# A change to a kernel

A Trainium2 kernel in raw Bass for eight cores. Each change is traced through the code before it is run; then its result is given, and at the end why.

## The inputs

From the reference program:

~~~python
kernel_name = 'mk_seq_postln_d1_jaxref_1024_d92851'
def setup_inputs(seed: int = 0):
    np.random.seed(seed)
    _w = jnp.asarray
    def _L0_attn_setup():
        import jax, jax.numpy as jnp
        import numpy as np
        import math
        D_MODEL = 1024
        N_HEADS = 16
        D_K = D_MODEL // N_HEADS
        MAX_REL = 32
        key = jax.random.key(seed)
        ks = jax.random.split(key, 8)
        B, S = (8, 1024)
        x = jax.random.normal(ks[0], (B, S, D_MODEL), dtype=jnp.float32)
        scale = 1.0 / math.sqrt(D_MODEL)
        Wq = jax.random.normal(ks[1], (D_MODEL, D_MODEL), dtype=jnp.float32) * scale
        Wk = jax.random.normal(ks[2], (D_MODEL, D_MODEL), dtype=jnp.float32) * scale
        Wv = jax.random.normal(ks[3], (D_MODEL, D_MODEL), dtype=jnp.float32) * scale
        Wo = jax.random.normal(ks[4], (D_MODEL, D_MODEL), dtype=jnp.float32) * scale
        b_o = jnp.zeros((D_MODEL,), dtype=jnp.float32)
        rel_k_emb = jax.random.normal(ks[5], (2 * MAX_REL + 1, D_K), dtype=jnp.float32) * 0.02
        rel_v_emb = jax.random.normal(ks[6], (2 * MAX_REL + 1, D_K), dtype=jnp.float32) * 0.02
        return {'x': x, 'Wq': Wq, 'Wk': Wk, 'Wv': Wv, 'Wo': Wo, 'b_o': b_o, 'rel_k_emb': rel_k_emb, 'rel_v_emb': rel_v_emb}
    _L0_attn_in = _L0_attn_setup()
    def _L0_ffn_setup():
        import jax, jax.numpy as jnp
        import numpy as np
        B, S, D_MODEL, D_HIDDEN = (4, 2048, 1024, 4096)
        def act_quant(x):
            scale = 127.0 / jnp.clip(jnp.max(jnp.abs(x), axis=-1, keepdims=True), 1e-05)
            return jnp.clip(jnp.round(x * scale), -128, 127) / scale
        def weight_quant(w):
            scale = 1.0 / jnp.clip(jnp.mean(jnp.abs(w)), 1e-05)
            return jnp.clip(jnp.round(w * scale), -1, 1) / scale
        def bit_linear(x, w):
            xq = x + jax.lax.stop_gradient(act_quant(x) - x)
            wq = w + jax.lax.stop_gradient(weight_quant(w) - w)
            return jnp.einsum('bsd,hd->bsh', xq, wq)
        def depthwise_conv1d(x_bcl, w, b):
            y = jax.lax.conv_general_dilated(x_bcl, w, window_strides=(1,), padding=[(1, 1)], dimension_numbers=('NCH', 'OIH', 'NCH'), feature_group_count=x_bcl.shape[1])
            return y + b[None, :, None]
        key = jax.random.key(seed)
        ks = jax.random.split(key, 5)
        lim1 = 1.0 / np.sqrt(D_MODEL)
        lim2 = 1.0 / np.sqrt(D_HIDDEN)
        limc = 1.0 / np.sqrt(3.0)
        return {'x': jax.random.normal(ks[0], (B, S, D_MODEL), dtype=jnp.float32), 'w1': jax.random.uniform(ks[1], (D_HIDDEN, D_MODEL), jnp.float32, -lim1, lim1), 'conv_w': jax.random.uniform(ks[2], (D_HIDDEN, 1, 3), jnp.float32, -limc, limc), 'conv_b': jax.random.uniform(ks[3], (D_HIDDEN,), jnp.float32, -limc, limc), 'w2': jax.random.uniform(ks[4], (D_MODEL, D_HIDDEN), jnp.float32, -lim2, lim2)}
    _L0_ffn_in = _L0_ffn_setup()
    _d = {
        "L0_attn_x": _L0_attn_in["x"],
        "L0_attn_Wq": _L0_attn_in["Wq"],
        "L0_attn_Wk": _L0_attn_in["Wk"],
        "L0_attn_Wv": _L0_attn_in["Wv"],
        "L0_attn_Wo": _L0_attn_in["Wo"],
        "L0_attn_b_o": _L0_attn_in["b_o"],
        "L0_attn_rel_k_emb": _L0_attn_in["rel_k_emb"],
        "L0_attn_rel_v_emb": _L0_attn_in["rel_v_emb"],
        "L0_ffn_w1": _L0_ffn_in["w1"],
        "L0_ffn_conv_w": _L0_ffn_in["conv_w"],
        "L0_ffn_conv_b": _L0_ffn_in["conv_b"],
        "L0_ffn_w2": _L0_ffn_in["w2"],
    }
    _x0 = _d["L0_attn_x"]
    _d["L0_attn_x"] = jax.random.normal(jax.random.fold_in(jax.random.key(seed), 1), (8, 2048, 1024), dtype=_x0.dtype)
    del _x0
    return _d
~~~

## The kernel

This version passes the check below. Parts that the changes do not touch are left out, as marked.

~~~python
import numpy as np
import concourse.bass as bass
import concourse.mybir as mybir
from contextlib import ExitStack
from concourse.bass_utils import run_bass_kernel_spmd
F32 = mybir.dt.float32
BF16 = mybir.dt.bfloat16
FP8 = mybir.dt.float8e4
AF = mybir.ActivationFunctionType
ALU = mybir.AluOpType
AX = mybir.AxisListType.X
RND_C = 1.5 * 2 ** 23
LOW = -3.0e38
S, D, H, DH = 2048, 1024, 16, 4096
NT, KC, HC = S // 128, D // 128, DH // 128
NPAIR = 32
# ... lines 17 to 19 left out
WIN = 192
CW = WIN + 96
CPAD = 8 * CW + 96
# ... lines 23 to 28 left out
class Prog:
# ... lines 30 to 47 left out
        self.w2_in = dt("w2_in", [DH, D], F32, kind="ExternalInput")
# ... lines 49 to 56 left out
    def _sbuf(self):
        nc = self.nc
        arena = nc.alloc_sbuf_tensor("arena", [128, SB_BYTES], mybir.dt.uint8)
        base = nc.lookup_mloc(arena).addr
        top = [base]
        def at(name, cols, dtype, alias=None, rows=128):
            n = (cols * mybir.dt.size(dtype) + 31) & ~31
            off = top[0] if alias is None else alias
            if alias is None:
                top[0] += n
            return nc.alloc_sbuf_tensor_at(name, [rows, cols], dtype, offset=off)
        o_kt, o_qt, o_vh, o_vl, o_a = (base + 32768 * i for i in range(5))
        o_w = o_a + 65536
        top[0] = o_w
        self.kt = at("kt", 8 * S, BF16, o_kt)
        self.qt = at("qt", 8 * S, BF16, o_qt)
# ... lines 73 to 78 left out
        K = 1024
        self.pt = at("pt", NPT * 1024, BF16, o_a)
        self.pw = at("pw", 8 * WIN, BF16, o_a + 12 * K)
        self.ut = at("ut", 2 * 1024, BF16, o_a + 15 * K)
        self.mrow = at("mrow", 2 * 512, BF16, o_a + 19 * K)
        self.mcol = at("mcol", 512, BF16, o_a + 21 * K)
        self.rec = at("rec", 512, F32, o_a + 22 * K)
# ... lines 86 to 92 stand in the diff
        self.bob = at("bob", D, F32, o_w)
        self.wo = at("wo", KC * D, BF16, o_a + 32 * K)
# ... lines 95 to 97 left out
        self.xq2 = at("xq2", HC * 512, BF16, o_qt)
        self.xqt = at("xqt", KC * S, BF16, o_vh)
        self.h2 = at("h2", HC * 512, F32, o_a)
# ... lines 101 to 110 stand in the diff
        self.rkt = at("rkt", 65, F32, o_qt + 640)
        self.rvd_st = at("rvd_st", 64, F32, o_qt + 928)
        self.ident = at("ident", 128, BF16)
        self.identf = at("identf", 128, F32)
        self.gk = at("gk", WIN, BF16)
# ... lines 116 to 122 stand in the diff
        self.epsc = at("epsc", 1, F32)
        self.n2s = at("n2s", 16, F32)
        self.wsum = at("wsum", 64, F32)
        self.sw = at("sw", 10, F32)
        self.st = at("st", 2 * 22, F32, nc.lookup_mloc(self.gk).addr)
# ... lines 128 to 130 left out
    def _psum(self):
# ... lines 132 to 134 left out
        self.psm = nc.alloc_psum_tensor("psm", [128, 512], F32)
# ... lines 136 to 139 left out
    def _count(self):
        self.ej, n = {}, 0
        for i in range(4):
            self.ej["F", 0, i] = n
            n += 1
# ... lines 145 to 156 stand in the diff
            if 1 <= a <= NPAIR and s == 2:
                self.ej["M", a - 1, 0] = n
# ... lines 159 to 162 left out
    def rbank(self, j):
        return self.bank(j % 3)
    def ebank(self, j):
        return self.bank(3 + j % 3)
    def window(self, t):
        return (32 if t == 0 else 0), (160 if t == NT - 1 else WIN)
# ... lines 169 to 193 left out
    def dve_consts(self, e):
# ... lines 195 to 202 left out
        e.memset(self.rvd[:, 64:128], 0.0)
        e.memset(self.sel[1][:, :], 1.0)
# ... lines 205 to 217 stand in the diff
        e.tensor_scalar(self.gk[:, 128:191], self.rkt[:, 1:64], self.rkt[:, 64:65], None, ALU.subtract)
        e.tensor_sub(self.dmix[96:128, :], self.rv64[96:128, :], self.rv0[96:128, :])
# ... lines 220 to 287 left out
    def act_proj(self, e):
        s = self.sem
        for i in range(0, ABS_AT, 2):
            e.wait_ge(s["proj_ps"], i + 1)
            e.activation(self.proj_dst(i), self.bank(i % 8), AF.Copy,
                         scale=1.0 if i < 32 else 0.125).then_inc(s["proj_act"], 1)
# ... lines 294 to 305 left out
    def load_w(self, e, i, sem):
# ... lines 307 to 310 left out
        else:
            hc = i - 32
            e.dma_start(out=o, in_=self.w2_in[hc * 128:(hc + 1) * 128, :]).then_inc(sem, 16)
    def dve_proj(self, e):
# ... lines 315 to 324 left out
        for i in range(64, 96):
            tt, hf = (i - 64) // 2, i % 2
# ... lines 327 to 335 left out
    def pe_rel(self, e, pr, i):
        s = self.sem
        j = self.ej["F", pr, i]
        if j >= 3:
            e.wait_ge(s["e_done"], j - 2)
        hs = slice(i // 2 * 64, i // 2 * 64 + 64)
        for k in range(2):
            q = self.q0(pr) + (i % 2 * 2 + k) * 128
# ... lines 344 to 405 stand in the diff
        j = self.ej["W", pr, i]
        hs = slice(hp * 64, hp * 64 + 64)
        e.wait_ge(s["e_done"], j - 2)
        for k in range(2):
# ... lines 410 to 427 stand in the diff
        m.then_inc(s["e_ps"], 1)
    def pe_av(self, e, pr, u):
        s = self.sem
        e.wait_ge(s["e_done"], self.ej["S", pr, u] + 2)
# ... lines 432 to 435 left out
        for kind, c0, c1 in self.kinds(pr // 8, u):
# ... lines 437 to 443 left out
        for hp in range(2):
# ... lines 445 to 449 left out
        for hp in range(2):
# ... lines 451 to 456 left out
    def pe_attention(self, e):
# ... lines 458 to 463 left out
        for i in range(4):
            self.pe_rel(e, 0, i)
# ... lines 466 to 479 stand in the diff
                j = self.ej["ws", 0, 0]
                e.wait_ge(s["e_done"], j - 2)
                e.wait_ge(s["w_sc"], 1)
                e.matmul(self.ebank(j)[:, 0:2], self.onesf[:, :], self.sw[:, 6:8],
                         start=True, stop=True).then_inc(s["e_ps"], 1)
# ... lines 485 to 491 left out
    def act_rel(self, e, pr, i):
        s = self.sem
        j = self.ej["F", pr, i]
        e.wait_ge(s["e_ps"], j + 1)
        if pr >= 2 and i == 0:
            e.wait_ge(s["f_out"], 32 * (pr - 1))
        o = ((pr % 2) * 8 + 2 * i) * WIN
        e.activation(self.fbuf[:, o:o + 2 * WIN], self.ebank(j)[:, 0:2 * WIN], AF.Copy).then_inc(s["e_done"], 1)
    def act_exp(self, e, pr, u, hp):
# ... lines 501 to 506 left out
        e.activation(self.pt[:, o:o + 512], self.ebank(j), AF.Exp).then_inc(s["e_done"], 1)
    def act_window(self, e, pr, i):
        s = self.sem
        j, hp = self.ej["W", pr, i], i // 2
# ... lines 511 to 520 stand in the diff
        e.wait_ge(s["e_ps"], j + 1)
        if pr >= 2:
            e.wait_ge(s["av"], pr - 1)
        o = pr % 2 * 512
        e.activation(self.mrow[:, o:o + 512], self.ebank(j), AF.Copy).then_inc(s["e_done"], 1)
# ... lines 526 to 531 left out
    def act_inv(self, e, pr):
        s = self.sem
        e.wait_ge(s["ln"], 2 * pr + 1)
        e.activation(self.rec[:, :], self.rec[:, :], AF.Exp, scale=-1.0).then_inc(s["ln"], 1)
    def act_attention(self, e):
        s = self.sem
        e.wait_ge(s["proj_dve"], 96 - ABS_AT // 2)
        for i in range(4):
            self.act_rel(e, 0, i)
# ... lines 541 to 546 stand in the diff
                self.act_ln(e, b - 1)
            if 0 <= b < NPAIR:
# ... lines 549 to 556 stand in the diff
                self.act_mrow(e, a - 1)
            if T == WS_AT + 2:
                j = self.ej["ws", 0, 0]
                e.wait_ge(s["e_ps"], j + 1)
                e.activation(self.sw[:, 8:10], self.ebank(j)[:, 0:2], AF.Copy).then_inc(s["e_done"], 1)
    def mxcol(self, pr, hp, tl, c):
        return ((pr % 2 * 2 + hp) * 4 + tl) * 6 + c
    def dve_max(self, e, T):
        s = self.sem
        pr, st = divmod(T, 16)
        tl, c = divmod(st, 4)
        g = pr // 8
        edge = 128 * (4 * g + tl) - 32
        for hp in range(2):
# ... lines 571 to 577 left out
            if k < 512:
                n = o + c + (2 if tl == 0 else 1) if k == 0 else o + g + 1
                r = e.reduce_max(self.mx[:, n:n + 1], b[:, k:512], axis=AX)
# ... lines 581 to 595 stand in the diff
        e.tensor_add(far, far, dl).then_inc(s["m"], 1)
        if pr:
            e.wait_ge(s["e_ps"], self.ej["M", pr - 1, 0] + 1)
        e.tensor_copy(col(2), dl.rearrange("p (h t) -> p h t", t=4)).then_inc(s["m"], 1)
# ... lines 600 to 609 stand in the diff
        e.wait_ge(s["ln"], 2 * pr + 2)
        q = self.q0(pr)
        e.tensor_mul(self.qt[:, q:q + 512], self.psc[:, :], self.rec[:, :]).then_inc(s["nrm"], 1)
    def dve_attention(self, e):
# ... lines 614 to 620 left out
        e.memset(self.pw[:, :], 0.0).then_inc(s["a_set"], 1)
        e.wait_ge(s["a_set"], 1)
        for T in range(NSTEP + 2):
            a, st = divmod(T, 16)
            b, u = divmod(T - LAG, 16)
# ... lines 626 to 636 stand in the diff
            if u == 1 and b >= 1:
                self.dve_normalise(e, b - 1)
# ... lines 639 to 643 left out
            if T == WS_AT:
                e.wait_ge(s["w_abs"], 64)
                e.reduce_sum(self.sw[:, 6:8], self.wsum[:, :].rearrange("p (a c) -> p a c", c=32),
                             axis=AX).then_inc(s["w_sc"], 1)
# ... lines 648 to 698 left out
        for hp in range(2):
# ... lines 700 to 726 left out
        for hp in range(2):
# ... lines 728 to 844 left out
    def act_norm1(self, e):
        s = self.sem
        for i in range(NT + 1):
# ... lines 848 to 854 left out
            if i >= 1:
# ... lines 856 to 859 left out
                e.activation(self.qtmp[:, (i - 1) % 2 * D: (i - 1) % 2 * D + D], self.xr[(i - 1) % 5][:, :], AF.Identity,
                             bias=self.rndc[:, :], scale=self.st1(i - 1, 19)).then_inc(s["qt1"], 1)
    def f1bank(self, f):
        return (self.pss[0][:, 0:512], self.pss[0][:, 512:1024], self.pss[1][:, 0:512])[f % 3]
    def f2bank(self, tl):
        return (self.pss[1][:, 512:1024], self.pss[2][:, 0:512], self.pss[2][:, 512:1024], self.psc[:, :])[tl]
# ... lines 866 to 872 left out
    def sp_ffn(self, e):
# ... lines 874 to 880 left out
        for b in range(4):
            for tl in range(4):
                r = b * 512 + tl * 128
                if b:
                    e.wait_ge(s["out%d" % tl], 16 * b)
                e.dma_start(out=self.y[:, tl * D:(tl + 1) * D],
                            in_=self.x1_d[r:r + 128, :]).then_inc(s["y_in%d" % tl], 16)
            for q in range(8 * b + 3, 8 * b + 11):
                if q < 32:
# ... lines 890 to 896 stand in the diff
            e.wait_ge(s["out%d" % tl], 64)
    def pe_f1(self, e, f):
        s = self.sem
        b, hc = f // HC, f % HC
        if f >= 3:
            e.wait_ge(s["cv"], 2 * (f - 2))
        for kc in range(KC):
            m = e.matmul(self.f1bank(f), self.w1q[:, kc * DH + hc * 128: kc * DH + hc * 128 + 128],
# ... lines 905 to 928 stand in the diff
            e.wait_ge(s["hl_pre"], 2)
        for tl in range(4):
# ... lines 931 to 960 stand in the diff
        s = self.sem
        b, hc = f // HC, f % HC
        e.wait_ge(s["f1"], f + 1)
        if b:
# ... lines 965 to 1034 stand in the diff
        k = 4 * b
        e.reduce_max(q2[:, 0:4], self.psm[:, :].rearrange("p (t c) -> p t c", c=128), axis=AX).then_inc(s["s2"], 1)
        e.wait_ge(s["s2"], k + 1)
        e.tensor_scalar(q2[:, 4:8], q2[:, 0:4], 1e-5, None, ALU.max).then_inc(s["s2"], 1)
        e.wait_ge(s["s2"], k + 2)
        e.reciprocal(q2[:, 8:12], q2[:, 4:8])
        e.tensor_scalar(self.a2[b % 2], q2[:, 4:8], self.sw[:, 5:6], None, ALU.mult).then_inc(s["s2"], 1)
        e.wait_ge(s["s2"], k + 3)
# ... lines 1043 to 1096 stand in the diff
        e.wait_ge(s["cwb_in"], 32)
        cwj = [bass.AP(self.cw, tap * HC, [[3 * HC, 128], [1, HC], [0, 3]]) for tap in (0, 2)]
        ps = self.psm[:, 0:HC * 6].rearrange("p (c t a) -> p c t a", t=3, a=2)
        hal = self.hal[:, :].rearrange("p (c t a) -> p c t a", t=3, a=2)
        for a in range(2):
            e.tensor_mul(hal[:, :, :, a], ps[:, :, :, a], cwj[a]).then_inc(s["hl_pre"], 1)
# ... lines 1103 to 1133 stand in the diff
        self.a2 = [self.q2[:, 12:16], self.q2[:, 16:20]]
        with ExitStack() as ctx:
# ... lines 1136 to 1174 left out
def kernel(L0_attn_x, L0_attn_Wq, L0_attn_Wk, L0_attn_Wv, L0_attn_Wo, L0_attn_b_o,
# ... lines 1176 to 1180 left out
    cw = np.asarray(L0_ffn_conv_w, f).reshape(HC, 128, 3)
# ... lines 1182 to 1202 left out
~~~

## The check

Each version is built for the chip and then run in the instruction-level simulator with its race detector on. The run must end, and the outputs must be finite and agree with the reference within bounds. A version can fail by a data race, a semaphore race, a deadlock, NaN or inf, wrong values, a read of memory that it has not written, or a refusal by the build. The simulator fills memory that was never written with NaN and refuses most reads of bytes that still belong to an earlier tile.

## Change 1, to the kernel above

~~~diff
--- before.py
+++ after.py
@@ -86,7 +86,7 @@
         self.fbuf = at("fbuf", 2 * 8 * WIN, BF16, o_a + 53 * K)
         self.cb = [at("cb%d" % i, CPAD, BF16, o_a + o * K) for i, o in enumerate((24, 59, 48))]
         self.mx = at("mx", 2 * 48, F32, o_a + 29 * K)
-        self.m8 = at("m8", 24, F32, o_a + 29 * K + 384)
+        self.m8 = at("m8", 32, F32, o_a + 29 * K + 384)
         self.onesf = at("onesf", 128, F32, o_a + 29 * K + 512)
         self.xr = [at("xr%d" % i, D, F32, o) for i, o in enumerate(
             (o_w + 4 * K, o_w + 8 * K, o_a, o_a + 4 * K, o_a + 8 * K))]
@@ -101,10 +101,13 @@
         self.w2s = at("w2s", 3 * 4096, FP8, o_vl)
         self.y = at("y", 4 * D, F32, o_vl + 12 * K)
         self.acc2 = at("acc2", 2 * 512, F32, o_vl + 28 * K)
+        self.habs = at("habs", 2048, F32, o_w + 4 * K)
         self.s2c = at("s2c", 4 * 128, F32, o_w)
         self.hal = at("hal", HC * 6, F32, o_w + 2048)
         self.cw = at("cw", 3 * HC, F32, o_w + 2816)
         self.cbi = at("cbi", HC, F32, o_w + 3200)
+        self.st2 = at("st2", 4 * 12, F32, o_w + 3328)
+        self.neg2 = at("neg2", 4, F32, o_w + 3520)
         self.wst = at("wst", 3 * 1024, F32)
         self.w16 = at("w16", 3 * 2048, BF16, o_w)
         self.zrow = at("zrow", 320, BF16, o_qt)
@@ -116,7 +119,6 @@
         self.rvd = at("rvd", 128, BF16)
         self.dmix = at("dmix", 64, BF16)
         self.sel = [at("sel%d" % i, 128, BF16) for i in range(3)]
-        self.selw = at("selw", WIN, BF16)
         self.onesb = at("onesb", 64, BF16)
         self.rv64 = at("rv64", 64, F32)
         self.rv0 = at("rv0", 64, F32)
@@ -145,12 +147,12 @@
         for T in range(NSTEP):
             a, s = divmod(T, 16)
             b, u = divmod(T - LAG, 16)
+            if a + 1 < NPAIR and s < 4:
+                self.ej["F", a + 1, s] = n
+                n += 1
             if 0 <= b < NPAIR:
                 self.ej["S", b, u] = n
                 n += 2
-            if a + 1 < NPAIR and s < 4:
-                self.ej["F", a + 1, s] = n
-                n += 1
             if 0 <= b < NPAIR and u < 4:
                 self.ej["W", b, u] = n
                 n += 1
@@ -205,13 +207,11 @@
         e.memset(self.sel[2][:, 0:96], 1.0)
         e.memset(self.sel[2][:, 96:128], 0.0)
         e.memset(self.dmix[:, :], 0.0)
-        e.memset(self.selw[:, :], 0.0)
         e.memset(self.sel[0][:, :], 0.0).then_inc(s["c_set"], 1)
         e.wait_ge(s["c_set"], 2)
         for r in (0, 64):
             e.memset(self.sel[2][r:r + 2, 96:128], 1.0)
             e.memset(self.sel[0][r:r + 2, :], 1.0)
-            e.memset(self.selw[r:r + 2, :], 1.0)
         e.wait_ge(s["c_in"], 16 * 5)
         e.tensor_scalar(self.gk[:, 0:128], bass.AP(self.rkt, 0, [[65, 128], [0, 128]]),
                         self.rkt[:, 64:65], None, ALU.subtract)
@@ -344,62 +344,76 @@
             m = e.matmul(self.ebank(j)[:, k * WIN:(k + 1) * WIN], self.qt[hs, q:q + 128], self.gk[hs, :],
                          start=(k == 0), stop=(k == 1))
         m.then_inc(s["e_ps"], 1)
-    def pe_first(self, e, T):
-        s = self.sem
+    def band_part(self, T):
         pr, st = divmod(T, 16)
         tl, c = divmod(st, 4)
         t = (pr // 8) * 4 + tl
         w0, w1 = self.window(t)
-        base = 128 * t - 32
-        a, b = max(base + w0, 512 * c), min(base + w1, 512 * c + 512)
-        if st == 0:
-            e.wait_ge(s["c_skew%d" % (pr % 3)], 32 * (pr // 3 + 1))
-        last = [None, None]
+        return max(128 * t - 32 + w0, 512 * c), min(128 * t - 32 + w1, 512 * c + 512)
+    def pe_first(self, e, T):
+        s = self.sem
+        pr, st = divmod(T, 16)
+        tl, c = divmod(st, 4)
+        t = (pr // 8) * 4 + tl
+        a, b = self.band_part(T)
         for hp in range(2):
             j = 2 * T + hp
             if j >= 3:
                 e.wait_ge(s["mx"], j - 2)
             hs = slice(hp * 64, hp * 64 + 64)
             p = (pr % 8) * S
-            last[hp] = e.matmul(self.rbank(j), self.qt[hs, p + t * 128: p + t * 128 + 128],
-                                self.kt[hs, p + c * 512: p + c * 512 + 512], start=True, stop=a >= b)
-        if a < b:
-            for hp in range(2):
-                cb = 96 + (hp * 4 + tl) * CW + a - base
-                last[hp] = e.matmul(self.rbank(2 * T + hp)[:, a - 512 * c: b - 512 * c], self.ident[:, :],
-                                    self.cb[pr % 3][:, cb: cb + b - a], start=False, stop=True)
+            m = e.matmul(self.rbank(j), self.qt[hs, p + t * 128: p + t * 128 + 128],
+                         self.kt[hs, p + c * 512: p + c * 512 + 512], start=True, stop=a >= b)
+            if a >= b:
+                m.then_inc(s["r_ps"], 1)
+    def pe_first_band(self, e, T):
+        s = self.sem
+        pr, st = divmod(T, 16)
+        tl, c = divmod(st, 4)
+        a, b = self.band_part(T)
+        if a >= b:
+            return
+        base = 128 * ((pr // 8) * 4 + tl) - 32
+        e.wait_ge(s["c_skew%d" % (pr % 3)], 32 * (pr // 3 + 1))
         for hp in range(2):
-            last[hp].then_inc(s["r_ps"], 1)
+            cb = 96 + (hp * 4 + tl) * CW + a - base
+            e.matmul(self.rbank(2 * T + hp)[:, a - 512 * c: b - 512 * c], self.ident[:, :],
+                     self.cb[pr % 3][:, cb: cb + b - a], start=False, stop=True).then_inc(s["r_ps"], 1)
+    def near(self, pr, u):
+        return [tl for tl in range(4) if abs(u - (pr // 8) * 4 - tl) <= 1]
     def pe_second(self, e, pr, u):
         s = self.sem
         g, p = pr // 8, (pr % 8) * S
         j = self.ej["S", pr, u]
         q = self.q0(pr)
-        last = [None, None]
+        near = self.near(pr, u)
         for hp in range(2):
             if j + hp >= 3:
                 e.wait_ge(s["e_done"], j + hp - 2)
             hs = slice(hp * 64, hp * 64 + 64)
             e.matmul(self.ebank(j + hp), self.kt[hs, p + u * 128: p + u * 128 + 128],
                      self.qt[hs, q:q + 512], start=True, stop=False)
-        for tl in range(4):
-            d = u - 4 * g - tl
-            if abs(d) > 1:
-                continue
-            for hp in range(2):
-                cb = (hp * 4 + tl) * CW + 128 * (d + 1)
-                e.matmul(self.ebank(j + hp)[:, tl * 128:tl * 128 + 128],
-                         self.cb[pr % 3][:, cb:cb + 128], self.ident[:, :], start=False, stop=False)
         if u == 0:
             e.wait_ge(s["e_done"], self.ej["M", pr, 0] + 1)
         for kind, c0, c1 in self.kinds(g, u):
             for hp in range(2):
                 r = slice(hp * 64, hp * 64 + 64)
                 o = pr % 2 * 512
-                last[hp] = e.matmul(self.ebank(j + hp)[:, c0:c1], self.sel[kind][r, :],
-                                    self.mrow[r, o + c0:o + c1], start=False, stop=(c1 == 512))
+                m = e.matmul(self.ebank(j + hp)[:, c0:c1], self.sel[kind][r, :],
+                             self.mrow[r, o + c0:o + c1], start=False, stop=(not near and c1 == 512))
+                if not near and c1 == 512:
+                    m.then_inc(s["e_ps"], 1)
+    def pe_second_band(self, e, pr, u):
+        s = self.sem
+        j = self.ej["S", pr, u]
+        near = self.near(pr, u)
         for hp in range(2):
-            last[hp].then_inc(s["e_ps"], 1)
+            for tl in near:
+                cb = (hp * 4 + tl) * CW + 128 * (u - (pr // 8) * 4 - tl + 1)
+                m = e.matmul(self.ebank(j + hp)[:, tl * 128:tl * 128 + 128],
+                             self.cb[pr % 3][:, cb:cb + 128], self.ident[:, :], start=False, stop=(tl == near[-1]))
+            if near:
+                m.then_inc(s["e_ps"], 1)
     def pe_window(self, e, pr, i):
         s = self.sem
         hp = i // 2
@@ -410,18 +424,28 @@
             tl = i % 2 * 2 + k
             t = (pr // 8) * 4 + tl
             w0, w1 = self.window(t)
-            o = self.ebank(j)[:, k * WIN + w0:k * WIN + w1]
             q, kb = self.q0(pr) + tl * 128, (pr % 8) * S + 128 * t - 32
-            cb, mr = 96 + (hp * 4 + tl) * CW, pr % 2 * 512 + tl * 128
-            e.matmul(o, self.qt[hs, q:q + 128], self.kt[hs, kb + w0:kb + w1], start=True, stop=False)
-            e.matmul(o, self.ident[:, :], self.cb[pr % 3][:, cb + w0:cb + w1], start=False, stop=False)
-            m = e.matmul(o, self.mrow[hs, mr:mr + 128], self.selw[hs, 0:w1 - w0], start=False, stop=True)
+            e.matmul(self.ebank(j)[:, k * WIN + w0:k * WIN + w1], self.qt[hs, q:q + 128],
+                     self.kt[hs, kb + w0:kb + w1], start=(k == 0), stop=False)
+    def pe_window_band(self, e, pr, i):
+        s = self.sem
+        j = self.ej["W", pr, i]
+        w = [self.window((pr // 8) * 4 + i % 2 * 2 + k) for k in range(2)]
+        if w[0] == w[1]:
+            m = e.matmul(self.ebank(j)[:, 0:2 * WIN].rearrange("p (a c) -> p a c", c=WIN), self.ident[:, :],
+                         bass.AP(self.cb[pr % 3], 96 + 2 * i * CW, [[CPAD, 128], [CW, 2], [1, WIN]]),
+                         start=False, stop=True)
+        else:
+            for k in range(2):
+                cb = 96 + (2 * i + k) * CW
+                m = e.matmul(self.ebank(j)[:, k * WIN + w[k][0]:k * WIN + w[k][1]], self.ident[:, :],
+                             self.cb[pr % 3][:, cb + w[k][0]:cb + w[k][1]], start=False, stop=(k == 1))
         m.then_inc(s["e_ps"], 1)
     def pe_mrow(self, e, pr):
         s = self.sem
         j = self.ej["M", pr, 0]
         e.wait_ge(s["e_done"], j - 2)
-        e.wait_ge(s["m"], 7 * (pr + 1))
+        e.wait_ge(s["m"], 8 * (pr + 1))
         for tl in range(4):
             m = e.matmul(self.ebank(j)[:, tl * 128:tl * 128 + 128], self.mcol[:, tl * 128:tl * 128 + 128],
                          self.ident[:, :], start=True, stop=True)
@@ -466,14 +490,20 @@
         for T in range(NSTEP + 1):
             a, st = divmod(T, 16)
             b, u = divmod(T - LAG, 16)
+            if a + 1 < NPAIR and st < 4:
+                self.pe_rel(e, a + 1, st)
             if 0 <= b < NPAIR:
                 self.pe_second(e, b, u)
             if a < NPAIR:
                 self.pe_first(e, T)
-            if a + 1 < NPAIR and st < 4:
-                self.pe_rel(e, a + 1, st)
             if 0 <= b < NPAIR and u < 4:
                 self.pe_window(e, b, u)
+            if 0 <= b < NPAIR:
+                self.pe_second_band(e, b, u)
+            if a < NPAIR:
+                self.pe_first_band(e, T)
+            if 0 <= b < NPAIR and u < 4:
+                self.pe_window_band(e, b, u)
             if 1 <= a <= NPAIR and st == 2:
                 self.pe_mrow(e, a - 1)
             if T == WS_AT + 2:
@@ -511,10 +541,12 @@
         e.wait_ge(s["e_ps"], j + 1)
         if i % 2 == 0:
             e.wait_ge(s["u_out%d" % hp], 16 * pr)
-        t = (pr // 8) * 4 + i % 2 * 2
-        c0, c1 = self.window(t)[0], WIN + self.window(t + 1)[1]
-        o = 2 * i * WIN
-        e.activation(self.pw[:, o + c0:o + c1], self.ebank(j)[:, c0:c1], AF.Exp).then_inc(s["e_done"], 1)
+        for k in range(2):
+            n = 2 * i + k
+            w0, w1 = self.window((pr // 8) * 4 + n % 4)
+            a = e.activation(self.pw[:, n * WIN + w0:n * WIN + w1], self.ebank(j)[:, k * WIN + w0:k * WIN + w1],
+                             AF.Exp, bias=self.m8[:, 24 + n:25 + n])
+        a.then_inc(s["e_done"], 1)
     def act_mrow(self, e, pr):
         s = self.sem
         j = self.ej["M", pr, 0]
@@ -541,6 +573,8 @@
         for T in range(NSTEP + 2):
             a, st = divmod(T, 16)
             b, u = divmod(T - LAG, 16)
+            if a + 1 < NPAIR and st < 4:
+                self.act_rel(e, a + 1, st)
             if 0 <= b < NPAIR:
                 self.act_exp(e, b, u, 0)
             if u == 1 and b >= 1:
@@ -549,8 +583,6 @@
                 self.act_exp(e, b, u, 1)
             if u == 1 and b >= 1:
                 self.act_inv(e, b - 1)
-            if a + 1 < NPAIR and st < 4:
-                self.act_rel(e, a + 1, st)
             if 0 <= b < NPAIR and u < 4:
                 self.act_window(e, b, u)
             if 1 <= a <= NPAIR and st == 2:
@@ -581,15 +613,15 @@
             r.then_inc(s["mx"], 1)
     def dve_rowmax(self, e, pr):
         s, g = self.sem, pr // 8
-        k = 7 * pr
-        far, near, m = (self.m8[:, 8 * i:8 * i + 8] for i in range(3))
+        k = 8 * pr
+        far, near, m, neg = (self.m8[:, 8 * i:8 * i + 8] for i in range(4))
         mx = self.mx[:, pr % 2 * 48:pr % 2 * 48 + 48].rearrange("p (t c) -> p t c", c=6)
         dl = bass.AP(self.cb[pr % 3], 96, [[CPAD, 128], [CW, 8]])
         def col(i):
             return bass.AP(self.mcol, i, [[512, 128], [64, 2], [128, 4]])
         e.wait_ge(s["mx"], 32 * (pr + 1))
         if pr:
-            e.wait_ge(s["m"], 7 * pr)
+            e.wait_ge(s["m"], 8 * pr)
         e.reduce_max(far, mx[:, :, 0:g + 1], axis=AX).then_inc(s["m"], 1)
         e.reduce_max(near, mx[:, :, g + 1:6], axis=AX).then_inc(s["m"], 1)
         e.wait_ge(s["m"], k + 1)
@@ -600,10 +632,12 @@
         e.wait_ge(s["m"], k + 3)
         e.tensor_max(m, far, near).then_inc(s["m"], 1)
         e.wait_ge(s["m"], k + 5)
+        if pr:
+            e.wait_ge(s["e_done"], self.ej["W", pr - 1, 3] + 1)
+        e.tensor_scalar(neg, m, -1.0, None, ALU.mult).then_inc(s["m"], 1)
         e.tensor_scalar(col(0), m.rearrange("p (h t) -> p h t", t=4), -1.0, None, ALU.mult).then_inc(s["m"], 1)
-        e.wait_ge(s["m"], k + 6)
-        e.scalar_tensor_tensor(col(1), m.rearrange("p (h t) -> p h t", t=4), -1.0, col(0), ALU.mult,
-                               ALU.subtract).then_inc(s["m"], 1)
+        e.wait_ge(s["m"], k + 7)
+        e.tensor_sub(col(1), neg.rearrange("p (h t) -> p h t", t=4), col(0)).then_inc(s["m"], 1)
     def dve_normalise(self, e, pr):
         s = self.sem
         e.wait_ge(s["av"], pr + 1)
@@ -626,11 +660,11 @@
             if a < NPAIR:
                 if st == 0 and a in (16, 24):
                     g = a // 8
-                    e.wait_ge(s["m"], 7 * a)
+                    e.wait_ge(s["m"], 8 * a)
                     e.memset(bass.AP(self.mx, g, [[96, 128], [48, 2], [24, 2]]), LOW).then_inc(s["mlow"], 1)
                     e.wait_ge(s["mlow"], g - 1)
                 if st == 0 and a >= 2:
-                    e.wait_ge(s["m"], 7 * (a - 1))
+                    e.wait_ge(s["m"], 8 * (a - 1))
                 self.dve_max(e, T)
                 if st == 15:
                     self.dve_rowmax(e, a)
@@ -890,7 +924,7 @@
                     self.sp_w2(e, q)
             for tl in range(4):
                 r = b * 512 + tl * 128
-                e.wait_ge(s["n2"], 13 * b + 10 + tl)
+                e.wait_ge(s["yn"], 4 * b + tl + 1)
                 e.dma_start(out=self.out_d[r:r + 128, :],
                             in_=self.y[:, tl * D:(tl + 1) * D]).then_inc(s["out%d" % tl], 16)
         for tl in range(4):
@@ -905,24 +939,39 @@
                          self.xqt[:, kc * S + b * 512: kc * S + b * 512 + 512],
                          start=(kc == 0), stop=(kc == KC - 1))
         m.then_inc(s["f1"], 1)
-    def pe_f2(self, e, b, j):
+    def pe_f2(self, e, b, j, c):
         s = self.sem
         q = 8 * b + j
-        e.wait_ge(s["w2_in%d" % (q % 3)], 16 * (q // 3 + 1))
+        if c == 0:
+            e.wait_ge(s["w2_in%d" % (q % 3)], 16 * (q // 3 + 1))
         if j < 4:
-            e.wait_ge(s["q"], HC * b + 8 * (j + 1))
-        if j % 4 == 0 and q:
-            e.wait_ge(s["ev"], 4 * (q // 4))
-        for i in range(8):
-            hc = j % 4 * 8 + i
+            e.wait_ge(s["q"], HC * b + 8 * j + 2 * c + 2)
+        last = b == 3 and j == 7 and c >= 2
+        if last:
+            if c == 3:
+                for tl in range(4):
+                    for i in range(4, 8):
+                        m = self.pe_f2_one(e, q, i, tl)
+                    m.then_inc(s["f2"], 1)
+            return
+        for i in range(2 * c, 2 * c + 2):
             for tl in range(4):
-                m = e.matmul(self.f2bank(tl), self.xq2[:, hc * 512 + tl * 128: hc * 512 + tl * 128 + 128],
-                             self.w2s[:, q % 3 * 4096 + i * 512: q % 3 * 4096 + i * 512 + 512],
-                             start=(hc == 0), stop=(hc == HC - 1))
-        m.then_inc(s["f2"], 1)
+                if q and j % 4 == 0 and i == 0:
+                    e.wait_ge(s["ev"], 4 * (q // 4 - 1) + tl + 1)
+                m = self.pe_f2_one(e, q, i, tl)
+        if c == 3:
+            m.then_inc(s["f2"], 1)
+    def pe_f2_one(self, e, q, i, tl):
+        hc = q % 4 * 8 + i
+        return e.matmul(self.f2bank(tl), self.xq2[:, hc * 512 + tl * 128: hc * 512 + tl * 128 + 128],
+                        self.w2s[:, q % 3 * 4096 + i * 512: q % 3 * 4096 + i * 512 + 512],
+                        start=(hc == 0), stop=(hc == HC - 1))
     def pe_scale2(self, e, b):
         s = self.sem
-        e.wait_ge(s["ab"], 15 * (b + 1))
+        n = b * HC + HC
+        if b < 3:
+            self.pe_f1(e, n)
+        e.wait_ge(s["ab"], 16 * (b + 1))
         if b:
             e.wait_ge(s["q"], HC * b)
         else:
@@ -931,30 +980,36 @@
             m = e.matmul(self.psm[:, tl * 128:(tl + 1) * 128], self.acc2[:, tl * 128:(tl + 1) * 128],
                          self.identf[:, :], start=True, stop=True, is_transpose=True)
         m.then_inc(s["am_T"], 1)
+        if b < 3:
+            self.pe_f1(e, n + 1)
         e.wait_ge(s["s2"], 4 * (b + 1))
         for tl in range(4):
             m = e.matmul(self.psm[:, tl * 128:(tl + 1) * 128], self.s2c[:, tl * 128:(tl + 1) * 128],
                          self.identf[:, :], start=True, stop=True)
         m.then_inc(s["s2_ps"], 1)
+        if b < 3:
+            self.pe_f1(e, n + 2)
     def pe_ffn(self, e):
         s = self.sem
         e.wait_ge(s["w1q_in"], 64)
         e.wait_ge(s["z"], NT)
-        for m in range(2):
-            e.wait_ge(s["xqt%d" % m], 16 * 8)
+        e.wait_ge(s["xqt0"], 16 * 7)
+        e.wait_ge(s["xqt1"], 16 * 6)
         for hc in range(HC):
             for kc in range(KC):
                 m = e.matmul(self.psm[:, hc * 6:hc * 6 + 6], self.w1q[:, kc * DH + hc * 128: kc * DH + hc * 128 + 128],
                              bass.AP(self.xqt, kc * S + 511, [[KC * S, 128], [512, 3], [1, 2]]),
                              start=(kc == 0), stop=(kc == KC - 1))
         m.then_inc(s["hal_ps"], 1)
+        for m in range(2):
+            e.wait_ge(s["xqt%d" % m], 16 * 8)
         for b in range(5):
             for j in range(8):
-                if b < 4:
-                    for c in range(4):
+                for c in range(4):
+                    if b < 4 and not (b and j == 0 and c < 3):
                         self.pe_f1(e, b * HC + 4 * j + c)
-                if b:
-                    self.pe_f2(e, b - 1, j)
+                    if b:
+                        self.pe_f2(e, b - 1, j, c)
             if b < 4:
                 self.pe_scale2(e, b)
     def act_ident(self, e, f):
@@ -965,70 +1020,100 @@
             e.wait_ge(s["q"], HC * (b - 1) + hc // 2 * 2 + 2)
         e.activation(self.h2[:, hc * 512:(hc + 1) * 512], self.f1bank(f), AF.Identity,
                      bias=self.cbi[:, hc:hc + 1], scale=self.cw[:, HC + hc:HC + hc + 1]).then_inc(s["id"], 1)
-    def act_silu(self, e, b, j):
-        s = self.sem
-        e.wait_ge(s["hl"], 8 * b + j + 1)
-        h = self.h2[:, j * 2048:(j + 1) * 2048]
+    def act_silu(self, e, b, v):
+        s = self.sem
+        e.wait_ge(s["hl"], 16 * b + v + 1)
+        h = self.h2[:, v * 1024:(v + 1) * 1024]
         e.activation(h, h, AF.Silu).then_inc(s["si"], 1)
+    def act_abs(self, e, b, v):
+        s = self.sem
+        e.wait_ge(s["si"], 16 * b + v + 1)
+        if v == 0:
+            if b:
+                e.wait_ge(s["am_T"], b)
+            o = self.acc2[:, :]
+        else:
+            if v >= 3:
+                e.wait_ge(s["ab"], 16 * b + v - 2)
+            elif b:
+                e.wait_ge(s["ab"], 16 * b)
+            o = self.habs[:, v % 2 * 1024:v % 2 * 1024 + 1024]
+        e.activation(o, self.h2[:, v * 1024:(v + 1) * 1024], AF.Abs).then_inc(s["sa"], 1)
     def act_ffn(self, e):
-        e.wait_ge(self.sem["cwb_in"], 32)
+        s = self.sem
+        e.wait_ge(s["cwb_in"], 32)
+        for m in range(2):
+            e.wait_ge(s["x1_out%d" % m], 16 * ((NT - m + 4) // 5))
         for b in range(4):
             for j in range(8):
-                for c in range(4):
-                    self.act_ident(e, b * HC + 4 * j + c)
+                f = b * HC + 4 * j
+                self.act_ident(e, f)
                 if j:
-                    self.act_silu(e, b, j - 1)
-                if b >= 2 and j == 1:
+                    self.act_silu(e, b, 2 * j - 1)
+                self.act_ident(e, f + 1)
+                if j:
+                    self.act_abs(e, b, 2 * j - 1)
+                if b >= 2 and j == 2:
                     self.act_sd2(e, b - 2)
-            self.act_silu(e, b, 7)
+                if b >= 2 and j == 3:
+                    for tl in range(4):
+                        self.act_norm2(e, b - 2, tl)
+                self.act_ident(e, f + 2)
+                self.act_ident(e, f + 3)
+                self.act_silu(e, b, 2 * j)
+                self.act_abs(e, b, 2 * j)
+            self.act_silu(e, b, 15)
+            self.act_abs(e, b, 15)
         for b in (2, 3):
             self.act_sd2(e, b)
+            for tl in range(4):
+                self.act_norm2(e, b, tl)
     def act_sd2(self, e, b):
         s = self.sem
-        e.wait_ge(s["n2"], 13 * b + 8)
+        e.wait_ge(s["n2"], 18 * b + 16)
         e.activation(self.n2s[:, 8:12], bass.AP(self.n2s, 1, [[16, 128], [2, 4]]), AF.Sqrt,
                      bias=self.epsc[:, :]).then_inc(s["sd2"], 1)
-    def dve_conv(self, e, b, j):
-        s = self.sem
-        for g in range(2):
-            for tap in (0, 2):
-                for c in range(2):
-                    hc = 4 * j + 2 * g + c
-                    f = b * HC + hc
-                    ps, h = self.f1bank(f), self.h2
-                    w = self.cw[:, tap * HC + hc: tap * HC + hc + 1]
-                    if tap == 0:
-                        e.wait_ge(s["id"], f + 1)
-                        o, i0 = h[:, hc * 512 + 1:hc * 512 + 512], ps[:, 0:511]
-                        e.scalar_tensor_tensor(o, i0, w, o, ALU.mult, ALU.add).then_inc(s["cv0"], 1)
-                    else:
-                        e.wait_ge(s["cv0"], f + 1)
-                        o, i0 = h[:, hc * 512:hc * 512 + 511], ps[:, 1:512]
-                        e.scalar_tensor_tensor(o, i0, w, o, ALU.mult, ALU.add).then_inc(s["cv"], 2)
-        e.wait_ge(s["cv"], 2 * (b * HC + 4 * j + 4))
-        h = self.h2[:, j * 2048:(j + 1) * 2048].rearrange("p (c t) -> p c t", t=512)
-        hal = self.hal[:, j * 24:(j + 1) * 24].rearrange("p (c t) -> p c t", t=6)
+    def act_norm2(self, e, b, tl):
+        s = self.sem
+        if tl == 0:
+            e.wait_ge(s["n2"], 18 * b + 18)
+        y = self.y[:, tl * D:(tl + 1) * D]
+        e.activation(y, y, AF.Identity, bias=self.neg2[:, tl:tl + 1],
+                     scale=self.n2s[:, 12 + tl:13 + tl]).then_inc(s["yn"], 1)
+    def dve_tap(self, e, b, hc, tap):
+        s = self.sem
+        f = b * HC + hc
+        ps, h = self.f1bank(f), self.h2
+        w = self.cw[:, tap * HC + hc: tap * HC + hc + 1]
+        if tap == 0:
+            e.wait_ge(s["id"], f + 1)
+            o, i0 = h[:, hc * 512 + 1:hc * 512 + 512], ps[:, 0:511]
+            e.scalar_tensor_tensor(o, i0, w, o, ALU.mult, ALU.add).then_inc(s["cv0"], 1)
+        else:
+            e.wait_ge(s["cv0"], f + 1)
+            o, i0 = h[:, hc * 512:hc * 512 + 511], ps[:, 1:512]
+            e.scalar_tensor_tensor(o, i0, w, o, ALU.mult, ALU.add).then_inc(s["cv"], 2)
+    def dve_halo(self, e, b, v):
+        s = self.sem
+        e.wait_ge(s["cv"], 2 * (b * HC + 2 * v + 2))
+        h = self.h2[:, v * 1024:(v + 1) * 1024].rearrange("p (c t) -> p c t", t=512)
+        hal = self.hal[:, v * 12:(v + 1) * 12].rearrange("p (c t) -> p c t", t=6)
         if b:
             i = e.tensor_add(h[:, :, 0:1], h[:, :, 0:1], hal[:, :, 2 * b - 2:2 * b - 1])
         if b < 3:
             i = e.tensor_add(h[:, :, 511:512], h[:, :, 511:512], hal[:, :, 2 * b + 1:2 * b + 2])
         i.then_inc(s["hl"], 1)
-    def dve_absmax(self, e, b, j):
-        s = self.sem
-        e.wait_ge(s["si"], 8 * b + j + 1)
-        h = self.h2[:, j * 2048:(j + 1) * 2048].rearrange("p (c t) -> p t c", t=512)
-        k = 15 * b + 2 * j - 1
-        if j == 0:
-            if b:
-                e.wait_ge(s["am_T"], b)
-            e.tensor_reduce(self.acc2[:, 0:512], h, axis=AX, op=ALU.max,
-                            apply_absolute_value=True).then_inc(s["ab"], 1)
-        else:
-            e.wait_ge(s["ab"], k)
-            e.tensor_reduce(self.acc2[:, 512:1024], h, axis=AX, op=ALU.max,
-                            apply_absolute_value=True).then_inc(s["ab"], 1)
-            e.wait_ge(s["ab"], k + 1)
-            e.tensor_max(self.acc2[:, 0:512], self.acc2[:, 0:512], self.acc2[:, 512:1024]).then_inc(s["ab"], 1)
+    def dve_absmax(self, e, b, v):
+        s = self.sem
+        a = self.acc2[:, :]
+        e.wait_ge(s["sa"], 16 * b + v + 1)
+        if v >= 2:
+            e.wait_ge(s["ab"], 16 * b + v - 1)
+        e.tensor_max(a, a, self.habs[:, v % 2 * 1024:v % 2 * 1024 + 1024]).then_inc(s["ab"], 1)
+    def dve_fold(self, e, b):
+        s = self.sem
+        e.wait_ge(s["ab"], 16 * b + 15)
+        e.tensor_max(self.acc2[:, 0:512], self.acc2[:, 0:512], self.acc2[:, 512:1024]).then_inc(s["ab"], 1)
     def dve_scale2(self, e, b):
         s, q2 = self.sem, self.q2
         e.wait_ge(s["am_T"], b + 1)
@@ -1043,54 +1128,53 @@
         e.tensor_scalar(self.s2c[:, :].rearrange("p (t c) -> p t c", c=128),
                         bass.AP(self.q2, 8, [[20, 128], [1, 4], [0, 128]]), 127.0, None,
                         ALU.mult).then_inc(s["s2"], 1)
-    def dve_quant2(self, e, b, j):
-        s = self.sem
-        if j == 0:
+    def dve_mul2(self, e, b, p):
+        s = self.sem
+        if p == 0:
             e.wait_ge(s["s2_ps"], b + 1)
-            if b:
-                e.wait_ge(s["f2"], 8 * b)
-        for st in range(2):
-            for i in range(4):
-                hc = 8 * j + 2 * i
-                h = self.h2[:, hc * 512:(hc + 2) * 512]
-                k = HC * b + hc
-                if st == 0:
-                    e.tensor_mul(h.rearrange("p (c t) -> p c t", t=512), h.rearrange("p (c t) -> p c t", t=512),
-                                 bass.AP(self.psm, 0, [[512, 128], [0, 2], [1, 512]])).then_inc(s["qm"], 2)
-                else:
-                    e.wait_ge(s["qm"], k + 2)
-                    e.tensor_scalar(self.xq2[:, hc * 512:(hc + 2) * 512], h, RND_C, RND_C, ALU.add,
-                                    ALU.subtract).then_inc(s["q"], 2)
-    def dve_out(self, e, b, hf):
-        s = self.sem
-        e.wait_ge(s["f2"], 8 * b + 4 * hf + 4)
+        h = self.h2[:, p * 1024:(p + 1) * 1024].rearrange("p (c t) -> p c t", t=512)
+        e.tensor_mul(h, h, bass.AP(self.psm, 0, [[512, 128], [0, 2], [1, 512]])).then_inc(s["qm"], 2)
+    def dve_rnd2(self, e, b, p):
+        s = self.sem
+        if p == 0 and b:
+            e.wait_ge(s["f2"], 8 * b)
+        e.wait_ge(s["qm"], HC * b + 2 * p + 2)
+        e.tensor_scalar(self.xq2[:, p * 1024:(p + 1) * 1024], self.h2[:, p * 1024:(p + 1) * 1024], RND_C, RND_C,
+                        ALU.add, ALU.subtract).then_inc(s["q"], 2)
+    def dve_out(self, e, b, hf, tl):
+        s = self.sem
+        e.wait_ge(s["f2"], 8 * b + 4 * hf + 4 + (tl if b == 3 and hf else 0))
+        if hf == 0:
+            e.wait_ge(s["y_in%d" % tl], 16 * (b + 1))
+        y = self.y[:, tl * D + hf * 512: tl * D + hf * 512 + 512]
+        e.scalar_tensor_tensor(y, self.f2bank(tl), self.a2[b % 2][:, tl:tl + 1], y, ALU.mult,
+                               ALU.add).then_inc(s["ev"], 1)
+    def dve_part2(self, e, b, hf, tl):
+        s = self.sem
+        e.wait_ge(s["ev"], 8 * b + 4 * hf + tl + 1)
+        if b and hf == 0 and tl == 0:
+            e.wait_ge(s["n2"], 18 * b)
+        o = tl * 12 + hf * 6
+        e.bn_stats(self.st2[:, o:o + 6], self.y[:, tl * D + hf * 512: tl * D + hf * 512 + 512]).then_inc(s["n2"], 1)
+    def dve_stats2(self, e, b):
+        s, n2 = self.sem, self.n2s
+        k = 18 * b + 4
         for tl in range(4):
-            if hf == 0:
-                e.wait_ge(s["y_in%d" % tl], 16 * (b + 1))
-            y = self.y[:, tl * D + hf * 512: tl * D + hf * 512 + 512]
-            e.scalar_tensor_tensor(y, self.f2bank(tl), self.a2[b % 2][:, tl:tl + 1], y, ALU.mult,
-                                   ALU.add).then_inc(s["ev"], 1)
-    def dve_stats2(self, e, b):
-        s, st, n2 = self.sem, self.st, self.n2s
-        e.wait_ge(s["ev"], 8 * b + 8)
+            self.dve_part2(e, b, 1, tl)
         for tl in range(4):
-            y = self.y[:, tl * D:(tl + 1) * D]
-            if tl:
-                e.wait_ge(s["n2"], 13 * b + 2 * tl)
-            e.bn_stats(st[:, 0:6], y[:, 0:512])
-            e.bn_stats(st[:, 6:12], y[:, 512:1024]).then_inc(s["n2"], 1)
-            e.wait_ge(s["n2"], 13 * b + 2 * tl + 1)
+            e.wait_ge(s["n2"], k + tl + 1)
+            if tl == 0 and b:
+                e.wait_ge(s["yn"], 4 * b)
             e.bn_aggr(n2[:, 2 * tl:2 * tl + 2],
-                      st[:, 0:12].rearrange("p (a c) -> p a c", c=6)).then_inc(s["n2"], 1)
-    def dve_norm2(self, e, b):
+                      self.st2[:, tl * 12:tl * 12 + 12].rearrange("p (a c) -> p a c", c=6)).then_inc(
+                          s["n2"], 2)
+    def dve_inv2(self, e, b):
         s, n2 = self.sem, self.n2s
         e.wait_ge(s["sd2"], b + 1)
         e.reciprocal(n2[:, 12:16], n2[:, 8:12]).then_inc(s["n2"], 1)
-        e.wait_ge(s["n2"], 13 * b + 9)
-        for tl in range(4):
-            y = self.y[:, tl * D:(tl + 1) * D]
-            e.tensor_scalar(y, y, n2[:, 2 * tl:2 * tl + 1], n2[:, 12 + tl:13 + tl], ALU.subtract,
-                            ALU.mult).then_inc(s["n2"], 1)
+        e.wait_ge(s["n2"], 18 * b + 17)
+        e.scalar_tensor_tensor(self.neg2[:, :], bass.AP(self.n2s, 0, [[16, 128], [2, 4]]), -1.0, n2[:, 12:16],
+                               ALU.mult, ALU.mult).then_inc(s["n2"], 1)
     def dve_ffn(self, e):
         s = self.sem
         e.wait_ge(s["hal_ps"], 1)
@@ -1103,31 +1187,74 @@
         e.wait_ge(s["hl_pre"], 2)
         for b in range(5):
             for j in range(8):
-                if b and j < 4:
-                    self.dve_quant2(e, b - 1, j)
-                if b >= 2 and j == 0:
-                    self.dve_out(e, b - 2, 1)
+                t = 4 * j
+                conv, quant = b < 4, b >= 1 and j < 4
+                if quant:
+                    self.dve_mul2(e, b - 1, t)
+                    self.dve_mul2(e, b - 1, t + 1)
+                    self.dve_rnd2(e, b - 1, t)
+                if conv:
+                    self.dve_tap(e, b, t, 0)
+                if quant:
+                    self.dve_rnd2(e, b - 1, t + 1)
+                if conv and j > 1:
+                    self.dve_absmax(e, b, 2 * j - 2)
+                if conv:
+                    self.dve_tap(e, b, t, 2)
+                if quant:
+                    self.dve_mul2(e, b - 1, t + 2)
+                if conv:
+                    self.dve_tap(e, b, t + 1, 0)
+                if quant:
+                    self.dve_rnd2(e, b - 1, t + 2)
+                if conv:
+                    self.dve_tap(e, b, t + 1, 2)
+                if quant:
+                    self.dve_mul2(e, b - 1, t + 3)
+                if conv:
+                    self.dve_halo(e, b, 2 * j)
+                if b >= 2 and j == 1:
                     self.dve_stats2(e, b - 2)
-                if b >= 2 and j == 2:
-                    self.dve_norm2(e, b - 2)
+                if b >= 2 and j == 3:
+                    self.dve_inv2(e, b - 2)
+                if conv:
+                    self.dve_tap(e, b, t + 2, 0)
+                if quant:
+                    self.dve_rnd2(e, b - 1, t + 3)
+                if conv and j:
+                    self.dve_absmax(e, b, 2 * j - 1)
+                if conv:
+                    self.dve_tap(e, b, t + 2, 2)
+                    self.dve_tap(e, b, t + 3, 0)
                 if b and j == 4:
-                    self.dve_out(e, b - 1, 0)
-                if b < 4:
-                    self.dve_conv(e, b, j)
-                    if j:
-                        self.dve_absmax(e, b, j - 1)
+                    for tl in range(4):
+                        self.dve_out(e, b - 1, 0, tl)
+                if conv:
+                    self.dve_tap(e, b, t + 3, 2)
+                    self.dve_halo(e, b, 2 * j + 1)
+                if b and j == 6:
+                    for tl in range(4):
+                        self.dve_part2(e, b - 1, 0, tl)
             if b < 4:
-                self.dve_absmax(e, b, 7)
+                self.dve_absmax(e, b, 14)
+                if b:
+                    for tl in range(4):
+                        self.dve_out(e, b - 1, 1, tl)
+                self.dve_absmax(e, b, 15)
+                self.dve_fold(e, b)
                 self.dve_scale2(e, b)
-        self.dve_out(e, 3, 1)
-        self.dve_stats2(e, 3)
-        self.dve_norm2(e, 3)
+        for b in (2, 3):
+            if b == 3:
+                for tl in range(4):
+                    self.dve_out(e, b, 1, tl)
+            self.dve_stats2(e, b)
+            self.dve_inv2(e, b)
     SEMS = """c_in c_set c_ready c_ident z_out a_set wk_in wq_in wv_in wo_in x_in0 x_in1 x_in2 x_in3
         proj_ps proj_act proj_dve a_in0 a_in1 a_in2 w_abs w_sc w_in0 w_in1 w_in2 w_tern w_out0 w_out1 w_out2
         r_ps mx m mlow e_ps e_done f_out c_skew0 c_skew1 c_skew2 avs av ln nrm u_out0 u_out1 ut0 ut1
         bo_in xr_in0 xr_in1 xr_in2 xr_in3 xr_in4 xb o_ps z bn n1 xh qt1 xq1 sd1 sd2
         x1_out0 x1_out1 x1_out2 x1_out3 x1_out4 xqt0 xqt1 w1q_in
-        cwb_in hal_ps hl_pre f1 id cv0 cv hl si ab am_T s2 s2_ps qm q f2 ev n2
+        cwb_in hal_ps hl_pre f1 id cv0 cv hl si sa ab am_T s2 s2_ps qm q f2 ev n2 yn
         w2_in0 w2_in1 w2_in2 y_in0 y_in1 y_in2 y_in3 out0 out1 out2 out3""".split()
     def build(self):
         nc = self.nc
~~~

### Trace

1. Hunks in order.
- `m8` grows 24 to 32 columns; `habs`, `st2`, `neg2` are placed on the `o_w` region; `selw` goes.
- `_count`, PE and ACT put F before S in the e-bank order.
- `pe_first`, `pe_second`, `pe_window` are split, with band matmuls issued later in the step.
- `act_window` takes a bias from `m8[:, 24+n]`; `dve_rowmax` has 8 `m` increments instead of 7.
- `sp_ffn` waits on `yn` instead of `n2`.
- `pe_f2` is cut into four parts `c`, interleaved with `pe_f1`; `pe_scale2` issues three early `pe_f1`.
- The `hal` matmuls wait on fewer `xqt` DMAs.
- ACT gains `act_abs` and `act_norm2`; DVE work is cut into taps, halos, pairs and stats; semaphores `sa` and `yn` are added.

2. Space. `mx` takes 2*48*4 = 384 bytes, `m8` at +384 takes 128 and ends at 512, where `onesf` begins. `cbi` ends at o_w+3328, `st2` takes 192 to 3520, `neg2` 16 to 3536, below 4096. `habs` takes 8 KiB from o_w+4K to o_w+12K, over `xr0` and `xr1`. ACT waits `x1_out0` for 16*4 (tiles 0, 5, 10, 15) and `x1_out1` for 16*3 (tiles 1, 6, 11), which are their last stores. Closed.

3. E-bank order. Within a step `_count` takes F first, then the two S, then W. PE issues `pe_rel`, `pe_second`, `pe_window`, then the bands, so `e_ps` rises F, S, S, W; when `near` is empty the S increments come in `pe_second`, still before W. W waits `e_done` >= j-2, which needs item j-3, the one before the two S of this step, whose `e_ps` increment is already issued. ACT runs `act_rel`, both exps, then the window: the same order.

4. Can window k=1 with `start=False` add onto stale data? The k=0 matmul has `start=True` in the same bank on 128 partitions. The Trainium skill's PSUM page says that this clears the written bits of the whole 2 KiB bank on those quadrants, so k=1 overwrites and the band adds. The band offset 96+(2i+k)*CW equals the old 96+(hp*4+tl)*CW, because hp*4+tl = 2i+k. Closed.

5. `neg` has 8 columns in (h t) order, matching n = 2i+k. PE waits `m` >= 8(pr+1) before M, and every W of that pair follows M's completion, so the bias is written first. For reuse, DVE waits `e_done` past W(pr-1, 3) before writing `neg`. Counts: far, near, add, copy, max make 5, then neg 6, col(0) 7, col(1) 8; the wait k+7 covers both inputs. `LAG` is left out, so the step distance of that wait cannot be computed here.

6. The `hal` reads touch tokens 511, 512, 1023, 1024, 1535, 1536: tiles 3, 4, 7, 8, 11, 12. Even tile 12 is the seventh on `xqt0`, odd tile 11 the sixth on `xqt1`; the counts match. Whether a later DMA on the same semaphore can be in flight depends on lines left out.

7. Abs chain. `sa` reaches 16 per batch, v in order 0 to 15. `dve_absmax` runs v=1 to 15 and `dve_fold` adds one, so `ab` is 16 per batch, as `pe_scale2` expects. `act_abs` for v>=3 waits `ab` >= 16b+v-2, the reader of the same half of `habs`. In trip j, `absmax(2j-2)` needs ACT work of trip j-1, and `absmax(2j-1)` needs only idents f and f+1. No cycle there.

8. The f1/f2 interleave. PE now runs, for each c, `self.pe_f1(e, b * HC + 4 * j + c)` and then `self.pe_f2(e, b - 1, j, c)`. The wait inside is `if q and j % 4 == 0 and i == 0: e.wait_ge(s["ev"], 4 * (q // 4 - 1) + tl + 1)`, and i==0 falls in c==0. Question: can the matching `dve_out` run while PE stands at c==0?

Trip b=1, j=0: q=0, no `ev` wait. Chunks 0 to 2 were issued early in `pe_scale2` and chunk 3 comes at c=3, so DVE proceeds. Trips j=1 to 3 have no `ev` wait; `pe_f2` waits on `q`, at j=3, c=0 for 32*0+24+2 = 26. DVE supplies that with `rnd2` p=12, which precedes its first tap of the trip.

Trip b=1, j=4: PE at c=0 issues `pe_f1(48)`, chunk 16. Then `pe_f2(0, 4, 0)` has q=4 and waits `ev` >= 4*(1-1)+0+1 = 1.

9. Who raises `ev`? Only `dve_out`. Its first call in DVE order is `dve_out(e, 0, 0, tl)` under `if b and j == 4`, at b=1. The `dve_out(b - 1, 1, tl)` calls come at the end of that b. So `ev` is 0 at this point.

In DVE trip b=1, j=4, with t=16, the program order before it is: tap(16,0), absmax(6), tap(16,2), tap(17,0), tap(17,2), halo(8), tap(18,0), absmax(7), tap(18,2), tap(19,0). Only then comes `dve_out`.

tap(17,0) waits `id` >= 32+17+1 = 50. That increment is `act_ident(49)`, which waits `f1` >= 50. `f1` reaches 50 only when `pe_f1(49)` finishes, and PE issues that at c=1, after the `ev` wait.

10. Could an early f1 break this? The skip `not (b and j == 0 and c < 3)` concerns j=0 only; at j=4 chunks 17, 18 and 19 are still to be issued. PE executes its stream in order, so nothing passes the wait. The cycle is PE waits `ev`, DVE at tap(17,0) waits `id`, ACT waits `f1`, PE. In the removed code all four `pe_f1` preceded `pe_f2`, and `dve_out` preceded the convolution, so no cycle stood there.

11. Remaining places. After the DVE loop, `for b in (2, 3)` calls `dve_stats2(e, 2)` and `dve_inv2(e, 2)` again, although trip b=4 already ran them at j=1 and j=3 (those lines are not under `conv`). `n2` would then run ahead by 14 and `act_sd2(3)` could start on stale statistics, unordered with DVE. This lies at the tail, beyond the stop. The final `f2` count 31+4 = 35 matches 32+tl.

12. Ranking: the cycle at b=1, j=4 holds on every schedule and comes long before the repeated statistics. The attention hunks trace clean in the printed lines. The forecast is that the run stops with PE waiting on `ev`, ACT on `f1` and DVE on `id`.

Verdict before the run: it deadlocks (chance of passing: 3 in 100).

### Result

The version deadlocked.

~~~text
DeadlockException: Deadlock detected!
simulate(): machine quiescent with 5 timeline(s) still parked — deadlock:
  Core 0: DVE waits for ACT, ACT waits for PE, PE waits for DVE.
  Core 0: DVE is stuck at I-24140 (EventSemaphore, just before kernel.py:1091): s_id (Sem175) is 49 and must be >= 50. ACT I-19742 (Activation, kernel.py:1021) would add 1, but comes 2 instructions after I-19740, where ACT is stuck; 78 more instructions would add to it.
  Core 0: ACT is stuck at I-19740 (EventSemaphore, just before kernel.py:1021): s_f1 (Sem174) is 49 and must be >= 50. PE I-13455 (Matmult, kernel.py:938) would add 1, but comes 20 instructions after I-13435, where PE is stuck; 78 more instructions would add to it.
  Core 0: PE is stuck at I-13435 (EventSemaphore, just before kernel.py:966): s_ev (Sem188) is 0 and must be >= 1. DVE I-24158 (TensorScalarPtr, kernel.py:1150) would add 1, but comes 18 instructions after I-24140, where DVE is stuck; 31 more instructions would add to it.
  Core 0: PL is stuck at I-26898 (EventSemaphore, just after kernel.py:783): barrier_Pool_Activation_PE_DVE_SP_gather (Sem96) is 0 and must be >= 4. ACT I-26889 (Drain, just after kernel.py:1081) would add 1, but comes 469 instructions after I-19740, where ACT is stuck; 3 more instructions would add to it.
  Core 0: SP is stuck at I-26071 (EventSemaphore, just before kernel.py:905): s_f2 (Sem187) is 4 and must be >= 5. PE I-13497 (Matmult, kernel.py:966) would add 1, but comes 62 instructions after I-13435, where PE is stuck; 30 more instructions would add to it.
~~~

## Trying a fix

Steps 8 to 10 found this cycle: `s_ev` is 0 for PE at `pe_f2(0, 4, 0)`, and `s_f1` and `s_id` are 49 of 50. The repair issues `dve_out` before the taps. Same slip: `act_norm2` at j == 3 follows chunk 13, behind PE's wait for piece 11, loaded after `yn`; step 11's repeat goes too.

~~~diff
--- before.py
+++ after.py
@@ -1056,5 +1056,5 @@
                 if b >= 2 and j == 2:
                     self.act_sd2(e, b - 2)
-                if b >= 2 and j == 3:
+                if b >= 2 and j == 2:
                     for tl in range(4):
                         self.act_norm2(e, b - 2, tl)
@@ -1190,4 +1190,7 @@
                 t = 4 * j
                 conv, quant = b < 4, b >= 1 and j < 4
+                if b and j == 4:
+                    for tl in range(4):
+                        self.dve_out(e, b - 1, 0, tl)
                 if quant:
                     self.dve_mul2(e, b - 1, t)
@@ -1216,5 +1219,5 @@
                 if b >= 2 and j == 1:
                     self.dve_stats2(e, b - 2)
-                if b >= 2 and j == 3:
+                if b >= 2 and j == 2:
                     self.dve_inv2(e, b - 2)
                 if conv:
@@ -1227,7 +1230,4 @@
                     self.dve_tap(e, b, t + 2, 2)
                     self.dve_tap(e, b, t + 3, 0)
-                if b and j == 4:
-                    for tl in range(4):
-                        self.dve_out(e, b - 1, 0, tl)
                 if conv:
                     self.dve_tap(e, b, t + 3, 2)
@@ -1244,10 +1244,8 @@
                 self.dve_fold(e, b)
                 self.dve_scale2(e, b)
-        for b in (2, 3):
-            if b == 3:
-                for tl in range(4):
-                    self.dve_out(e, b, 1, tl)
-            self.dve_stats2(e, b)
-            self.dve_inv2(e, b)
+        for tl in range(4):
+            self.dve_out(e, 3, 1, tl)
+        self.dve_stats2(e, 3)
+        self.dve_inv2(e, 3)
     SEMS = """c_in c_set c_ready c_ident z_out a_set wk_in wq_in wv_in wo_in x_in0 x_in1 x_in2 x_in3
         proj_ps proj_act proj_dve a_in0 a_in1 a_in2 w_abs w_sc w_in0 w_in1 w_in2 w_tern w_out0 w_out1 w_out2
~~~

At the head of j == 4, `dve_out` needs only `f2` from PE's j == 3, whose `q` and `cv` counts DVE has already supplied. With `act_norm2` and `dve_inv2` at j == 2, SP passes `yn` before PE needs piece 11, and `act_sd2` still precedes both. Removing the repeat keeps `n2` at 18 per block. The remaining risk lies in unprinted waits of `sp_w2` and in numerical or race faults after the old stop; the printed counts close, so passing is likely. Chance of passing: 82 in 100.

The patched version passed the check.

The run confirms that the five edits together pass; no hunk was run alone, and the patched version was not run on a chip. They cure the cycle. The forecast's "needs only `f2`" is false: `dve_out` also waits `y_in` at hf 0. The second cycle rests partly on the left-out lines of `sp_w2`. Given up: the four `dve_out` calls stand before the taps of j == 4, not among them. The first of those taps needed chunk 16 in any case, which PE issues after its last `pe_f2` of j == 3. No further place shows.

## Why change 1 failed

The rule comes from the code: a wait holds everything issued behind it on that engine. Before the change all four `pe_f1` of a trip came before `pe_f2`, and `dve_out` came before the convolution. The second cycle has the same rule on SP: a load queued behind a `yn` wait cannot feed work that `yn` needs. A chip would hang too: the Trainium skill's hang page names an unsatisfiable set of semaphore waits as a usual cause.

The trace in hindsight. Steps 8 to 10 decided it and hold. Step 6 rested on left-out `xqt` DMA lines.

The repeated `dve_stats2(2)` and `dve_inv2(2)` of step 11 are absent from the patched version; their effect was not run.

The trace missed a likely second cycle, also not run: at b=2, j=3, c=0 PE needs w2 piece 11. SP's first range ends at 10, and SP then waits `yn`. `act_norm2(0)` followed `act_ident(77)`, which needs `pe_f1(77)` at c=1. The patched version runs `dve_inv2` and `act_norm2` at j=2, before PE needs that piece.

To carry over. When one engine's work is interleaved more finely with waits on another, trace each new wait to its increment and check that nothing before that increment needs work queued behind the wait, on the DMA-issuing queue as well.
